# A change to a kernel

A Trainium2 kernel in raw Bass. Each change is traced through the code before it is run; then its result is given, and at the end why.

## The inputs

From the reference program:

~~~python
kernel_name = 'mk_adaln_ffn_d1_seqx_r8_fa4d2c'
_drawn_inputs = setup_inputs
def setup_inputs(seed: int=0):
    np.random.seed(seed)
    _w = jnp.asarray
    def _rec_inputs():
        import jax
        import jax.numpy as jnp
        _rk = jax.random.key(seed)
        x = -0.000125 + 0.9999 * jax.random.normal(jax.random.fold_in(_rk, 1), (128, 32, 512), jnp.float32)
        _lenS = 32 - jax.random.randint(jax.random.fold_in(_rk, 7), (128,), 0, max(1, 32 // 4) + 1, jnp.int32)
        _lenS2 = 32 - jax.random.randint(jax.random.fold_in(_rk, 8), (128,), 0, max(1, 32 // 4) + 1, jnp.int32)
        cond_128 = 0.0061147 + 1.02565 * jax.random.normal(jax.random.fold_in(_rk, 11), (128, 128), jnp.float32)
        fside_S_0 = -0.022604 + 0.987366 * jax.random.normal(jax.random.fold_in(_rk, 12), (32,), jnp.float32)
        return (x, cond_128, fside_S_0)
    x, cond_128, fside_S_0 = _rec_inputs()
    def _L0_cond_setup():
        import jax, jax.numpy as jnp
        import numpy as np
        from jax import lax
        N, C_IN, L = (32, 32, 512)
        C_OUT, K, GROUPS = (32, 9, 4)
        C_DIM, PAD, STRIDE = (128, 4, 1)
        key = jax.random.key(seed)
        k1, k2, k3, k4, k5 = jax.random.split(key, 5)
        x = jax.random.normal(k1, (N, C_IN, L), dtype=jnp.float32)
        c = jax.random.normal(k2, (N, C_DIM), dtype=jnp.float32)
        weight = jax.random.normal(k3, (C_OUT, C_IN // GROUPS, K), dtype=jnp.float32)
        c_weight = jax.random.normal(k4, (C_OUT, C_DIM), dtype=jnp.float32)
        bias = jax.random.normal(k5, (C_OUT,), dtype=jnp.float32)
        return {'x': x, 'c': c, 'weight': weight, 'c_weight': c_weight, 'bias': bias}
    _L0_cond_all = _L0_cond_setup()
    _L0_cond_in = {k: v for k, v in _L0_cond_all.items() if k in ('weight', 'c_weight')}
    del _L0_cond_all
    def _L0_ffn_setup():
        import jax, jax.numpy as jnp
        import numpy as np
        D = 512
        F = 1376
        B, S = (4, 256)
        key = jax.random.key(seed)
        k_x, k_g, k_u, k_d = jax.random.split(key, 4)
        scale = 0.02
        return {'x': jax.random.normal(k_x, (B, S, D), dtype=jnp.float32), 'W_gate': jax.random.normal(k_g, (F, D), dtype=jnp.float32) * scale, 'W_up': jax.random.normal(k_u, (F, D), dtype=jnp.float32) * scale, 'W_down': jax.random.normal(k_d, (D, F), dtype=jnp.float32) * scale}
    _L0_ffn_all = _L0_ffn_setup()
    _L0_ffn_in = {k: v for k, v in _L0_ffn_all.items() if k in ('W_gate', 'W_up', 'W_down')}
    del _L0_ffn_all
    return {'x': x, 'cond_128': cond_128, 'fside_S_0': fside_S_0, 'L0_cond_weight': _L0_cond_in['weight'], 'L0_cond_c_weight': _L0_cond_in['c_weight'], 'L0_ffn_W_gate': _L0_ffn_in['W_gate'], 'L0_ffn_W_up': _L0_ffn_in['W_up'], 'L0_ffn_W_down': _L0_ffn_in['W_down']}
def setup_inputs(seed=0):
    import zlib
    import numpy as np
    out = dict(_drawn_inputs(seed))
    spreads = {}
    factors = {}
    for name, (base, spread) in spreads.items():
        noise = np.random.default_rng([zlib.crc32(name.encode()), seed]).standard_normal(out[name].shape)
        drawn = base * np.exp(spread * noise) if base else spread * noise
        out[name] = jnp.asarray(drawn.astype(out[name].dtype))
    for name, factor in factors.items():
        out[name] = (out[name] * factor).astype(out[name].dtype)
    return out
~~~

## The kernel

This version passes the check below. Parts that the changes do not touch are left out, as marked.

~~~python
from contextlib import ExitStack
import concourse.bass as bass
from concourse import mybir
F32 = mybir.dt.float32
F32R = mybir.dt.float32r
BF16 = mybir.dt.bfloat16
ALU = mybir.AluOpType
ACT = mybir.ActivationFunctionType
P = 128
def adaln_ffn(nc, x, cond, bias, conv_w, ctx_w, w_gate, w_up, w_down, out):
    N, CH, L = x.shape
    _, CG, TAPS = conv_w.shape
    F = w_gate.shape[0]
    G = CH // CG
    PAD = TAPS // 2
    R = P // CG
    KC = L // P
    JJ = P // R
    WB = 4
    STEPS = L // R // WB
    TOK = WB * P
    OB = TOK // N
    FC = -(-F // P)
    HEAD_P = R - PAD
    HEAD0 = HEAD_P * CG
    HALO = TAPS - 1
    QN = HALO + R
    TB0 = (R - HALO) * CG
    ROW = L + PAD
    CPG = STEPS + 1
    LD = 16
# ... lines 32 to 48 left out
    NG = 3
    NNAT = 4
# ... lines 51 to 73 left out
    with ExitStack() as ctx:
        def sb(name, shape, dt=F32, stack=ctx):
            return stack.enter_context(nc.sbuf_tensor(name, shape, dt))
        def sem(name):
            return ctx.enter_context(nc.semaphore(name))
        saved = nc.dram_tensor("saved", [SAVED, P, TOK], F32, kind="Internal").ap()
        g_all = sb("g_all", [P, FC, 2, TOK])
        hc_hi = sb("hc_hi", [P, KINDS, 2, TOK], F32R)
        hc_lo = sb("hc_lo", [P, KINDS, 2, TOK], F32R)
        ring = sb("ring", [P, NS, TOK], F32R)
        with ExitStack() as early:
            x_gate = sb("x_gate", [P, KC, P], F32, early)
            t_all = sb("t_all", [P, 4, 2, P], F32, early)
            up1 = sb("up1", [P, TOK], F32R, early)
            reorder = sb("reorder", [P, P], F32, early)
        g_hi = sb("g_hi", [P, NG, TOK], F32R)
        g_lo = sb("g_lo", [P, NG, TOK], F32R)
        stage = sb("stage", [P, KC, CG, P])
        mix = sb("mix", [P, 5, TOK])
# ... lines 93 to 110 stand in the diff
        win_first = g_all[:, 3:3 + KC, :, :].rearrange("p i a t -> p i (a t)").rearrange("p i (w n) -> p i w n", w=JJ)
        s_first = {K_S1: g_all[:, 7, :, :], K_S2: g_all[:, 8, :, :], K_S3: g_all[:, 10, :, :], K_S4: g_all[:, 9, :, :]}
        blk_first = copy0.rearrange("n (b r c) -> n b r c", b=WB, r=R)
        res = g_all[:, 8:10, :, :].rearrange("p a b t -> p (a b) t")
        ctx_w_rep = res[:, 0, :].rearrange("d (g p o) -> d g p o", g=G, p=R)
# ... lines 116 to 118 left out
        conv_w_t = res[0:CG * TAPS, 1, 384:384 + 3 * CH // 2].bitcast(BF16).rearrange("k (a o) -> k a o", a=3)
        conv_w_nat = res[0:CH, 1, 432:432 + CG * TAPS]
        conv_w_rest = res[0:CG * TAPS, 2, 160:160 + 2 * CH].rearrange("k (a o) -> k a o", a=2)
        ones = res[0:1, 2, 256:256 + P]
        bias_row = res[0:1, 2, 384:384 + G * CG]
        bias_rep = res[0:1, 3, :].rearrange("a (g m) -> a g m", g=G)
        SEL_W = QN + R - 1
        select_f32 = res[0:CG * TAPS, 2, 0:CG * SEL_W // 2]
        select = select_f32.bitcast(BF16).rearrange("k (s c) -> k s c", c=CG)
        banks = [ctx.enter_context(nc.psum_tensor(f"bank{n}", [P, TOK], F32)) for n in range(8)]
        chain_ps = (banks[0], banks[1])
        second_ps, third_ps = banks[2], banks[3]
        xt_ps, conv_ps, gate_ps, up_ps = banks[4:8]
# ... lines 132 to 138 left out
        consts = sem("consts")
# ... lines 140 to 159 left out
        down_loaded = [sem(f"down_loaded{i}") for i in range(NDOWN)]
        down_turned = sem("down_turned")
        down_hi_done = sem("down_hi_done")
        down_made = sem("down_made")
        x_first_loaded = [sem(f"x_first_loaded{i}") for i in range(KC)]
# ... lines 165 to 170 stand in the diff
        t_lo_done = sem("t_lo_done")
        conv_done = sem("conv_done")
        conv_out = sem("conv_out")
        staged = [sem(f"staged{i}") for i in range(KC)]
        s_done = {k: sem(f"s_done{k}") for k in (K_S1, K_S2, K_S3, K_S4)}
# ... lines 176 to 210 left out
        def hc_part(part, kind, q):
            return by_channel(part[:, kind, q, :])
        STAGED = JJ * LD
        def res_at(tt):
            return g_all[:, tt, 0, :]
        def slot_w(s, part, q, w):
            at = (2 * part + q) * P
            return ring[:, s % NS, at:at + w]
        def up1_w(part, q, w):
            at = (2 * part + q) * P
            return up1[:, at:at + w]
        def up1_half(part, w):
            return up1[:, 2 * part * P:2 * (part + 1) * P].rearrange("p (q f) -> p q f", q=2)[:, :, 0:w]
        def slot_half(s, part, w):
            return ring[:, s % NS, 2 * part * P:2 * (part + 1) * P].rearrange("p (q f) -> p q f", q=2)[:, :, 0:w]
        def last_use(s):
            g, n = group_of(s), s - base(group_of(s))
            if n < PRODUCTS:
                f, kind = phase1[n]
                return product_done[kind], FC * g + f + 1
            f, late = (n - PRODUCTS) // 2 % FC, (n - PRODUCTS) // (2 * FC)
# ... lines 232 to 238 stand in the diff
            r0 = (k % 2) * WB * R
            copy(blocks(grp, k)[:, :, :, :], x_place(grp, k // 2)[:, :, r0:r0 + WB * R]
# ... lines 241 to 249 stand in the diff
        def xt(grp):
            return xt_first if grp == 0 else (xt_hi[:], xt_lo[:])
        def xt_bank(grp, k):
            return chain_ps[0] if grp == 0 and k % 2 == 1 else xt_ps
        def conv_bank(grp, k):
            return third_ps if grp == 0 and k % 2 == 0 else conv_ps
        def windows(grp, i):
            return win_first[:, i] if grp == 0 else win
        def terms(w_hi, w_lo, v_hi, v_lo):
            return ((w_hi, v_hi), (w_lo, v_hi), (w_hi, v_lo))
        def ahead(g, m):
# ... lines 261 to 263 left out
            return steps[n] if g + 1 < G and 0 <= n < len(steps) else (None, None)
        def stage_window(queue, grp, i, w):
            queue.dma_start(stage[w * R:(w + 1) * R, i, :, :].rearrange("r o n -> r (o n)"), windows(grp, i)[:, w, :]
                            ).then_inc(staged[i], LD)
        block = ctx.enter_context(nc.Block())
        @block.sync
# ... lines 270 to 279 stand in the diff
                             ).then_inc(x_first_loaded[i], LD)
            def load_nat(f):
                w = width(f)
                for kind in range(2):
                    if 2 * f + kind >= NNAT:
                        sp.wait_ge((gate_turned, up_turned)[kind], f - NNAT // 2 + 1)
                    sp.dma_start(w_nat[0:w, (2 * f + kind) % NNAT, 0:L], (w_gate, w_up)[kind][f * P:f * P + w, :]
                                 ).then_inc(nat_loaded[(2 * f + kind) % NNAT], LD)
            def load_down(f):
                w = width(f)
                if f >= NDOWN:
                    sp.wait_ge(down_turned, f - NDOWN + 1)
                else:
                    sp.wait_ge((gate_turned, up_turned)[f % 2], FC - 1 + f // 2)
                sp.dma_start(down_nat(f)[:, :, 0:w], w_down[:, f * P:f * P + w].rearrange("(q d) f -> d q f", d=P)
                             ).then_inc(down_loaded[f % NDOWN], LD)
            def save_slot(s):
                sp.dma_start(saved[saved_index(s)], ring[:, s % NS, :].bitcast(F32)).then_inc(slot_stored[s % NS], LD)
            def save_products(f):
                for kind in (0, 1, 6, 3, 2, 4, 5):
                    sp.wait_ge(w_made[kind], f + 1)
                    save_slot(product_at(0, f, kind))
            def save_down(f):
                sp.wait_ge(down_made, f + 1)
                for part in range(2):
                    save_slot(down_at(0, f, 0, part))
            def refill(s):
# ... lines 307 to 310 left out
                sp.wait_ge(used, count)
                if is_made(s):
                    sp.wait_ge(slot_stored[s % NS], LD * made_in_slot(s))
                if group_of(new) < 2:
                    first = saved_index(new)
                    sp.wait_ge(slot_stored[first % NS], LD * made_in_slot(first))
                sp.dma_start(ring[:, new % NS, :].bitcast(F32), saved[saved_index(new)]).then_inc(slot_loaded[new % NS], LD)
            def stage_step(grp, k):
                sp.wait_ge(conv_out, CPG * grp + k + 2)
                for w in range(k % 2 * WB, (k % 2 + 1) * WB):
                    stage_window(sp, grp, k // 2, w)
            def load_res(g, tt):
                sp.wait_ge(g_lo_done, UNITS * g + units(g).index((tt, 0)) + 1)
                sp.dma_start(res_at(tt), x[:, g * 2 * OB + tt, :]).then_inc(res_loaded[tt], LD)
            def store_y(g, half):
                for tt in range(half * OB, (half + 1) * OB):
                    sp.wait_ge(y_added, 2 * OB * g + tt + 1)
                    sp.dma_start(out[:, g * 2 * OB + tt, :], res_at(tt)).then_inc(y_stored[tt], LD)
            def stored(g):
                for tt in range(2 * OB):
                    sp.wait_ge(y_stored[tt], LD * (g + 1))
            sp.dma_start(conv_w_nat, conv_w.rearrange("o c k -> o (c k)")).then_inc(small_in, LD)
# ... lines 333 to 348 left out
            for g in range(G):
# ... lines 350 to 372 left out
                if g + 2 < G:
                    sp.wait_ge(x_turned, STEPS * (g + 2))
# ... lines 375 to 390 left out
            for tt in range(2 * OB):
                sp.wait_ge(y_stored[tt], LD * G)
        @block.gpsimd
        def _(pool):
            pool.memset(ident[:], 0.0).then_inc(consts, 1)
            pool.memset(select_f32, 0.0).then_inc(consts, 1)
            pool.memset(tb_hi[:, 0:TB0].bitcast(F32), 0.0).then_inc(consts, 1)
            pool.memset(tb_lo[:, 0:TB0].bitcast(F32), 0.0).then_inc(consts, 1)
            pool.memset(ones, 1.0).then_inc(consts, 1)
            pool.wait_ge(consts, 5)
            pool.affine_select(out=ident[:], in_=ident[:], compare_op=ALU.not_equal, fill=1.0, base=0,
                               pattern=[[-1, P]], channel_multiplier=1).then_inc(consts, 1)
            sel = select[:, R - 1:R - 1 + TAPS, :]
            pool.affine_select(out=sel, in_=sel, compare_op=ALU.not_equal, fill=1.0, base=0,
                               pattern=[[-1, TAPS], [-TAPS, CG]], channel_multiplier=1).then_inc(consts, 1)
            def block_x(grp, k):
                pool.wait_ge(x_first_loaded[k // 2], LD)
                if k > 1:
                    pool.wait_ge(x_turned, k - 1)
# ... lines 410 to 424 left out
            def mix_t_lo(f):
                w = width(f)
                for kind in (K_S3, RAW_B2):
                    s = product_at(0, f, kind)
# ... lines 429 to 434 stand in the diff
            pool.wait_ge(bias_loaded, LD)
            pool.tensor_copy(bias_rep.rearrange("a g (r o) -> a g r o", r=R),
                             bias_row.rearrange("a (g r o) -> a g r o", g=G, r=1).broadcast_to([1, G, R, CG])).then_inc(consts, 1)
            block_x(0, 1)
            block_x(0, 2)
            wrap(0)
            block_x(0, 3)
            block_x(0, 4)
            block_x(0, 5)
            block_x(0, 6)
# ... lines 445 to 450 stand in the diff
            mix_h_first(0)
            mix_h_first(1)
            for g in range(G):
                for f in range(FC):
                    if g == 0 and f + 2 < FC:
                        wrap(f + 2)
# ... lines 457 to 462 stand in the diff
                pe.wait_ge(consts, 7)
                pe.wait_ge(small_in, LD)
                pe.transpose(xt_ps[0:CG * TAPS, 0:CH], conv_w_nat, ident[0:CH, 0:CH]).then_inc(setup_t, 1)
            def turn_ctx():
# ... lines 467 to 469 left out
            def ctx_products(groups):
                pe.wait_ge(ctx_w_ready, 1)
                pe.wait_ge(cond_ready, 1)
                pe.wait_ge(consts, 8)
                if groups[0] > 0:
                    pe.wait_ge(t_lo_done, 1)
                for g in groups:
                    to = ctx_bank(g)[:, g * P:(g + 1) * P]
                    pe.matmul(to, ctx_w_rep[:, g, :, :], cond_t, start=True, stop=False)
                    mm = pe.matmul(to, bias_rep[:, g, :], ones, start=False, stop=True)
                mm.then_inc(ctx_mm, 1)
            def toep_products():
                pe.wait_ge(conv_w_ready, 1)
                for q in range(QN):
                    bank, at = (setup_a, setup_b)[q // (QN // 2)], (q % (QN // 2)) * CH
                    first = QN - 1 - q
                    for n in range(3):
                        mm = pe.matmul(bank[:, at:at + CH], select[:, first:first + R, :], conv_w_t[:, n, :],
                                       start=n == 0, stop=n == 2)
                mm.then_inc(toep_mm, 1)
            def turn_x(grp, k):
                if k == 0:
                    pe.wait_ge(x_blocked_first, 1)
                    pe.wait_ge(conv_w_ready, 1)
                else:
                    pe.wait_ge(x_blocked, k)
                if k > 1:
                    pe.wait_ge(xt_lo_done, k - 1)
                for b in range(WB):
                    mm = pe.transpose(xt_bank(grp, k)[:, b * P:(b + 1) * P], blocks(grp, k)[:, b, :, :], ident[:])
                mm.then_inc(x_turned, 1)
            def reorder_toep():
                pe.wait_ge(toep_done, 2)
                pe.wait_ge(consts, 9)
                pe.wait_ge(xt_lo_done, STEPS)
                pe.wait_ge(g_done[1], 1)
                for grp in range(1, G):
                    to = conv_ps if grp == G - 1 else xt_ps
                    at = (grp - 1) % 2 * QN * CG
                    mm = pe.matmul(to[:, at:at + QN * CG], reorder[:], toep[:, grp, :, :], start=True, stop=True)
                mm.then_inc(toep_mm, 1)
            def conv_head(grp):
                if grp > 1:
                    pe.wait_ge(y_added, 2 * OB * (grp - 1))
                pe.wait_ge(t_lo_done, grp + 1)
                pe.wait_ge(xt_lo_done, STEPS * grp + 1)
                if grp == 1:
# ... lines 517 to 524 stand in the diff
                if grp > 0 or k > 0:
                    pe.wait_ge(conv_out, CPG * grp + k + (grp > 0))
                at = xt_at(grp, k)
                for n, (t, v) in enumerate(terms(ta_hi, ta_lo, *xt(grp))):
                    pe.matmul(bank[:], t[:], v[:, at:at + WB * P], start=n == 0, stop=False)
                cols = (WB if k < STEPS - 1 else WB - 1) * P
                pe.wait_ge(xt_hi_done, STEPS * grp + min(k + 2, STEPS))
                pe.wait_ge(xt_lo_done, STEPS * grp + min(k + 2, STEPS))
                for n, (t, v) in enumerate(terms(tb_hi, tb_lo, *xt(grp))):
                    mm = pe.matmul(bank[:, 0:cols], t[:], v[:, at + P:at + P + cols], start=False, stop=n == 2)
                mm.then_inc(conv_done, 1)
            def turn_gate(f):
# ... lines 537 to 540 left out
                for i in range(KC):
                    mm = pe.transpose(gate_ps[:, i * P:i * P + w], w_nat[0:w, 2 * f % NNAT, PAD + i * P:PAD + (i + 1) * P], ident[0:w, 0:w])
                mm.then_inc(gate_turned, 1)
            def turn_up(f):
# ... lines 545 to 550 left out
                for i in range(KC):
                    mm = pe.transpose(up_ps[:, i * P:i * P + w], w_nat[0:w, (2 * f + 1) % NNAT, PAD + i * P:PAD + (i + 1) * P], ident[0:w, 0:w])
                mm.then_inc(up_turned, 1)
            def down_bank(f):
                return gate_ps if f == 0 else (second_ps, chain_ps[1])[f % 2]
            def turn_down(f):
# ... lines 557 to 566 left out
                for q in range(KC):
                    mm = pe.transpose(down_bank(f)[0:w, q * P:(q + 1) * P], down_nat(f)[:, q, 0:w], ident[:])
                mm.then_inc(down_turned, 1)
            def product(g, f, kind):
                n, w, s = FC * g + f, width(f), product_at(g, f, kind)
                bank = (chain_ps[f % 2], second_ps, chain_ps[f % 2], third_ps, chain_ps[f % 2], chain_ps[f % 2], third_ps)[kind]
# ... lines 573 to 606 left out
                for q in range(2):
                    if f == (1 if g == 0 else 0):
                        pe.wait_ge(hc_done[kind], hc_count(g, q, kind))
                    for t, (wt, hv) in enumerate(terms(slot_w(s, 0, q, w), slot_w(s, 1, q, w), hc_hi[:, kind, q, :], hc_lo[:, kind, q, :])):
                        mm = pe.matmul(bank[0:w, :], wt, hv, start=fresh and q == 0 and t == 0, stop=q == 1 and t == 2,
                                       skip_group_check=not fresh)
                mm.then_inc(product_done[kind], 1)
            def plain(operand, weights, bank, start, done=None):
                w = width(0)
                for q in range(2):
# ... lines 617 to 621 left out
                    for t, (wt, hv) in enumerate(terms(w_hi, w_lo, hc_hi[:, operand, q, :], hc_lo[:, operand, q, :])):
                        mm = pe.matmul(bank[0:w, :], wt, hv, start=start and q == 0 and t == 0, stop=not start and q == 1 and t == 2)
# ... lines 624 to 640 left out
            def down(g, m):
                f, half = units(g)[m]
# ... lines 643 to 650 left out
                if f == 0 and half == 0:
# ... lines 652 to 655 left out
                    if g + 1 < G:
                        pe.wait_ge(conv_out, CPG * (g + 2))
                        pe.wait_ge(xt_lo_done, STEPS * (g + 2))
# ... lines 659 to 664 left out
                for tt in range(OB):
                    at = slice(tt * P, (tt + 1) * P)
                    hi, lo = g_hi[0:w, u % NG, at], g_lo[0:w, u % NG, at]
                    for t, (gs, wd) in enumerate(((hi, wd_hi), (hi, wd_lo), (lo, wd_hi))):
                        mm = pe.matmul(acc(half, tt)[:], gs, wd, start=f == 0 and t == 0, stop=f == FC - 1 and t == 2)
                    if f == FC - 1 and tt < OB - 1:
                        mm.then_inc(y_done, 1)
                mm.then_inc(down_done, 1)
# ... lines 673 to 689 left out
            ctx_products(range(1, G))
# ... lines 691 to 695 left out
            for g in range(G):
                conv = g + 1 < G
                if g > 0:
                    product(g, 0, 0)
                for f in range(1 if g == 0 else 0, FC):
# ... lines 701 to 703 left out
                        turn_up(2)
                    if conv and k == 1:
                        conv_head(g + 1)
                    if g == 0 and k == 0:
                        reorder_toep()
# ... lines 709 to 716 stand in the diff
                        turn_gate(f + 2)
                    if f + 1 < FC:
                        product(g, f + 1, 0)
                    else:
                        if g == 0:
# ... lines 722 to 732 left out
        def _(act):
            def hi(dst, src):
                return act.activation(dst, src, ACT.Copy)
            def split_toep(grp):
                if grp == 0:
                    act.wait_ge(toep_done, 2)
                else:
                    act.wait_ge(conv_done, CPG * grp)
                if grp == 1:
                    act.wait_ge(toep_mm, 2)
# ... lines 743 to 750 stand in the diff
                act.wait_ge(x_turned, STEPS * grp + k + 1)
                at = xt_at(grp, k)
                last = hi(xt(grp)[0][:, at:at + WB * P], x_split_from(grp, k))
                if grp > 0 and k % 2 == 0 and k > 0:
                    last = hi(xt_hi[:, 2 * WB * P:], x_turn[:, 0:P])
                last.then_inc(xt_hi_done, 1)
# ... lines 757 to 761 left out
            def w_raw(f, kind, src):
                s = product_at(0, f, kind)
                take_slot(s)
                hi(slot_half(s, 0, width(f)), src).then_inc(w_hi_done, 1)
            def w_mixed(f, kind):
# ... lines 767 to 769 left out
                hi(slot_half(s, 0, width(f)), t_all[:, T_OF[kind], :, 0:width(f)]).then_inc(w_hi_done, 1)
            def prepare(f, part):
                w = width(f)
                if part == 0:
# ... lines 774 to 777 left out
                    hi(x_gate[:, :, 0:w], gate_ps[:].rearrange("p (i f) -> p i f", i=KC)[:, :, 0:w]).then_inc(gate_kept, 1)
# ... lines 779 to 792 left out
            def split_down(f):
# ... lines 794 to 797 left out
                bank = gate_ps if f == 0 else (second_ps, chain_ps[1])[f % 2]
                hi(ring[0:w, down_at(0, f, 0, 0) % NS, :], bank[0:w, :]).then_inc(down_hi_done, 1)
# ... lines 800 to 821 left out
            def copy_chain(n, f, kind):
                done, to, copied = {0: (product_done[0], copy0, copied0), 2: (product_done[2], copy2, copied2),
# ... lines 824 to 843 left out
            def split_g(g, m):
                f, half = units(g)[m]
# ... lines 846 to 854 left out
                hi(g_hi[0:w, u % NG, :], g_all[0:w, f, half, :]).then_inc(g_hi_done, 1)
            def keep_ctx(n, groups):
                act.wait_ge(ctx_mm, n + 1)
                hi(ctxb[:, groups, :], ctx_bank(n - 1)[:].rearrange("p (g n) -> p g n", g=G)[:, groups, :]).then_inc(ctx_done, 1)
# ... lines 859 to 861 left out
            act.wait_ge(consts, 7)
# ... lines 863 to 866 left out
            hi(toep[:, :, 0:QN // 2, :], setup_a[:, 0:QN // 2 * CH].rearrange("p (q g o) -> p g q o", g=G, o=CG)).then_inc(toep_done, 1)
# ... lines 868 to 870 left out
            hi(cond_t, gate_ps[:, 0:P]).then_inc(cond_ready, 1)
# ... lines 872 to 881 left out
            act.wait_ge(conv_out, CPG)
# ... lines 883 to 899 left out
            for g in range(G):
                conv = g + 1 < G
                if g > 0:
                    copy_chain(FC * g, 0, 0)
                for f in range(1 if g == 0 else 0, FC):
                    n, k = FC * g + f, f - lag(g)
                    more = g == 0 and f + 1 < FC
                    last = f == FC - 1
                    if more:
# ... lines 909 to 915 stand in the diff
                        if g == 0:
# ... lines 917 to 922 stand in the diff
                    if last:
                        split_g(g, 1)
                    if more:
                        prepare(f + 1, 1)
# ... lines 927 to 931 left out
                    if last and g == 0:
# ... lines 933 to 945 left out
        def _(dve):
            def lo(dst, src, hi_part):
                return dve.tensor_tensor(dst, src, hi_part.bitcast(F32), ALU.subtract)
            def copy_ctx_w():
                dve.wait_ge(ctx_mm, 1)
                dve.tensor_copy(ctx_w_rep, up_ps[:, 0:CH].rearrange("d (g a o) -> d g a o", g=G, a=1)
                                .broadcast_to([P, G, R, CG])).then_inc(ctx_w_ready, 1)
            def split_conv_w():
                dve.wait_ge(setup_t, 1)
                for n in range(3):
                    rest = xt_ps[0:CG * TAPS, 0:CH] if n == 0 else conv_w_rest[:, n - 1, :]
                    last = dve.tensor_copy(conv_w_t[:, n, :], rest)
                    if n < 2:
                        last.then_inc(setup_t, 1)
# ... lines 960 to 962 left out
                last.then_inc(conv_w_ready, 1)
            def read_toep():
                dve.wait_ge(toep_mm, 1)
                q0 = QN // 2
                dve.tensor_copy(toep[:, :, q0:QN, :], setup_b[:, 0:q0 * CH].rearrange("p (q g o) -> p g q o", g=G, o=CG)
                                ).then_inc(toep_done, 1)
            def split_toep(grp):
                if grp == 0:
                    dve.wait_ge(toep_done, 2)
                dve.wait_ge(t_hi_done, grp + 1)
                t = [part[:].rearrange("p (q o) -> p q o", o=CG) for part in (ta_lo, ta_hi, tb_lo, tb_hi)]
                if grp == 0:
                    q0 = QN // 2
                    in_bank = [part[:, 0:q0 * CH].rearrange("p (q g o) -> p g q o", g=G, o=CG)[:, grp, :, :] for part in (setup_a, setup_b)]
# ... lines 977 to 982 stand in the diff
            def turn_x(grp, k):
                dve.wait_ge(x_loaded, LD * CG * (KC * (grp - 1) + k // 2 + 1))
                if grp == 1 and k == 0:
# ... lines 986 to 993 stand in the diff
                last = lo(xt(grp)[1][:, at:at + WB * P], x_split_from(grp, k), xt(grp)[0][:, at:at + WB * P])
                if grp > 0 and k % 2 == 0 and k > 0:
                    last = lo(xt_lo[:, 2 * WB * P:], x_turn[:, 0:P], xt_hi[:, 2 * WB * P:])
                last.then_inc(xt_lo_done, 1)
            def w_lo(f, kind, src):
                s, w = product_at(0, f, kind), width(f)
                dve.wait_ge(w_hi_done, w_hi_count(f, kind))
                lo(slot_half(s, 1, w), src, slot_half(s, 0, w)).then_inc(w_made[kind], 1)
            def prepare(f, part):
                w = width(f)
                up = up_ps[:].rearrange("p (i f) -> p i f", i=KC)
                if part == 0:
                    w_lo(f, RAW_A1, x_gate[:, 0:2, 0:w])
                    w_lo(f, RAW_A2, x_gate[:, 2:4, 0:w])
                elif part == 1:
                    if f == 0:
                        dve.wait_ge(w_hi_done, w_hi_count(f, K_S4))
                        lo(up1_half(1, w), up[:, 0:2, 0:w], up1_half(0, w))
# ... lines 1012 to 1020 left out
            def split_down(f):
                w = width(f)
                dve.wait_ge(down_hi_done, f + 1)
                bank = gate_ps if f == 0 else (second_ps, chain_ps[1])[f % 2]
                lo(ring[0:w, down_at(0, f, 0, 1) % NS, :], bank[0:w, :], ring[0:w, down_at(0, f, 0, 0) % NS, :]).then_inc(down_made, 1)
# ... lines 1026 to 1031 stand in the diff
                i = k // 2
                if k % 2 == 0 and grp > 0:
                    dve.wait_ge(staged[(i - 1) % KC], STAGED * (grp if i == 0 else grp + 1))
                dve.wait_ge(conv_done, CPG * grp + k + 2)
                to = windows(grp, i)
                w0, n = (k % 2) * WB, WB if k < STEPS - 1 else WB - 1
                last = dve.tensor_tensor(to[:, w0:w0 + n, :], conv_bank(grp, k)[:, 0:n * P].rearrange("p (w n) -> p w n", w=n),
                                         ctxb[:, grp:grp + 1, :].broadcast_to([P, n, P]), ALU.add)
                if k == STEPS - 1:
                    dve.tensor_tensor(to[0:HEAD0, JJ - 1, :], conv_bank(grp, k)[0:HEAD0, n * P:(n + 1) * P],
# ... lines 1042 to 1047 stand in the diff
                s = {k: by_channel(s_first[k][:, q, :]) for k in s_first}
                if kind == K_S1:
                    dve.wait_ge(staged[q], STAGED)
                    dve.wait_ge(staged[2 + q], STAGED)
                    dve.tensor_tensor(s[K_S1], b1, b2, ALU.add).then_inc(s_done[K_S1], 1)
                elif kind == K_S2:
# ... lines 1054 to 1059 left out
            def mix_h(g, kind, q):
                a1, a2, b1, b2 = (staged_at(half, side, q) for half in range(2) for side in range(2))
                if kind == K_S1:
                    dve.wait_ge(staged[q], STAGED * (g + 1))
                    dve.wait_ge(hc_done[RAW_B2], hc_count(g, q))
                    dve.tensor_tensor(b2, b1, b2, ALU.add).then_inc(s_done[K_S1], 1)
                elif kind == K_S3:
                    dve.wait_ge(staged[q], STAGED * (g + 1))
# ... lines 1068 to 1077 left out
            def split_h(g, kind, q):
                dve.wait_ge(hc_hi_done[kind], hc_count(g, q, kind))
                lo(hc_part(hc_lo, kind, q), hc_source(g, kind, q), hc_part(hc_hi, kind, q)).then_inc(hc_done[kind], 1)
            def split_b1(q):
                dve.wait_ge(hc_hi_done[RAW_B1], q + 1)
                lo(hc_part(hc_lo, RAW_B1, q), staged_at(1, 0, q), hc_part(hc_hi, RAW_B1, q)).then_inc(hc_done[RAW_B1], 1)
            def first_gated(half):
# ... lines 1085 to 1088 left out
                dve.tensor_tensor(g_all[0:w, 0, half, :], up[0:w, :], act[0:w], ALU.mult).then_inc(g_done[half], 1)
            def gate_a(n, f):
# ... lines 1091 to 1094 left out
                dve.tensor_tensor(act_a[0:w], second_ps[0:w, :], copy0[0:w], ALU.add).then_inc(gate_a_done, 1)
            def up_b(n, f):
                dve.wait_ge(copied4, n)
                w = width(f)
                dve.tensor_tensor(copy4[0:w], third_ps[0:w, :], copy4[0:w], ALU.add).then_inc(up_b_done, 1)
# ... lines 1100 to 1115 left out
            def split_g(g, m):
                f, half = units(g)[m]
                w, u = width(f), UNITS * g + m
                dve.wait_ge(g_hi_done, u + 1)
                lo(g_lo[0:w, u % NG, :], g_all[0:w, f, half, :], g_hi[0:w, u % NG, :]).then_inc(g_lo_done, 1)
            def add_residual(g, half):
                for tt in range(OB):
                    at = half * OB + tt
                    dve.wait_ge(res_loaded[at], LD * (g + 1))
                    if tt < OB - 1:
                        dve.wait_ge(y_done, 2 * (OB - 1) * g + (OB - 1) * half + tt + 1)
                    else:
                        dve.wait_ge(down_done, UNITS * g + units(g).index((FC - 1, half)) + 1)
                    dve.tensor_tensor(res_at(at), acc(half, tt)[:], res_at(at), ALU.add).then_inc(y_added, 1)
# ... lines 1130 to 1162 left out
            first_gated(1)
            prepare(1, 2)
            for g in range(G):
                conv = g + 1 < G
                for f in range(1 if g == 0 else 0, FC):
# ... lines 1168 to 1174 stand in the diff
                        read_head(g + 1)
                    if more:
                        prepare(f + 1, 0)
                    if n == 1:
                        mix_h_first(K_S4, 0)
# ... lines 1180 to 1187 stand in the diff
                            split_down(0)
                    if n == 1:
                        split_h(0, K_S4, 0)
                        split_h(0, K_S4, 1)
                    if last:
                        split_g(g, 1)
# ... lines 1194 to 1204 stand in the diff
                for m in range(2, UNITS):
                    split_g(g, m)
                    if g == 0 and m < FC:
                        split_down(m)
                    step, kind = ahead(g, m)
                    for q in range(2):
                        if step == "split":
                            split_h(g + 1, kind, q)
                        elif step == "sum":
# ... lines 1214 to 1234 left out
~~~

## The check

Each version is built for the chip and then run in the instruction-level simulator with its race detector on. The run must end, and the outputs must be finite and agree with the reference within bounds. A version can fail by a data race, a semaphore race, a deadlock, NaN or inf, wrong values, a read of memory that it has not written, or a refusal by the build. The simulator fills memory that was never written with NaN and refuses most reads of bytes that still belong to an earlier tile.

## Change 1, to the kernel above

~~~diff
--- before.py
+++ after.py
@@ -93,18 +93,22 @@
         w_nat = sb("w_nat", [P, NNAT, ROW])
         xt_hi = sb("xt_hi", [P, (2 * WB + 1) * P], F32R)
         xt_lo = sb("xt_lo", [P, (2 * WB + 1) * P], F32R)
-        x_in = sb("x_in", [P, CG, P])
-        x_blk = sb("x_blk", [P, WB, R, CG])
+        x_in = sb("x_in", [P, CG, HALO + P + HALO])
+        x_turn = sb("x_turn", [P, 2 * WB * P])
         win = sb("win", [P, JJ, P])
         head = sb("head", [P, P])
         ctxb = sb("ctxb", [P, G, P])
         toep = sb("toep", [P, G, QN, CG])
-        ta_hi = sb("ta_hi", [P, P], F32R)
-        ta_lo = sb("ta_lo", [P, P], F32R)
-        tb_hi = sb("tb_hi", [P, P], F32R)
-        tb_lo = sb("tb_lo", [P, P], F32R)
+        conv_t = sb("conv_t", [P, 4 * P], F32R)
         ident = sb("ident", [P, P])
         copy0, copy2, copy4, act_a, act_b = (mix[:, n, :] for n in range(5))
+        x_blk = x_turn[:, 0:WB * P].rearrange("n (b r c) -> n b r c", b=WB, r=R)
+        ta_hi, ta_lo, tb_hi, tb_lo = (conv_t[:, n * P:(n + 1) * P] for n in range(4))
+        PAIRED = 1
+        HALF = P // 2
+        pair_even, pair_odd = conv_t[:, 0:P], conv_t[:, HALF:HALF + P]
+        def paired(grp):
+            return grp >= PAIRED
         def down_nat(f):
             return w_nat[:, (f + 2) % NDOWN, 0:L].rearrange("d (q f) -> d q f", q=KC)
         x_first = g_all[:, 0:KC - 1, :, :].rearrange("p i a t -> p i (a t)").rearrange("p i (c l) -> p i c l", c=CG)
@@ -165,6 +169,8 @@
         x_loaded = sem("x_loaded")
         x_blocked = sem("x_blocked")
         x_turned = sem("x_turned")
+        x_padded = sem("x_padded")
+        conv_lo_out = sem("conv_lo_out")
         xt_hi_done = sem("xt_hi_done")
         xt_lo_done = sem("xt_lo_done")
         t_hi_done = sem("t_hi_done")
@@ -232,7 +238,7 @@
             half = late if g == 0 else 1
             return down_done, UNITS * g + units(g).index((f, half)) + 1
         def x_place(grp, i):
-            return x_first[:, i - 1] if grp == 0 and i > 0 else x_in[:]
+            return x_first[:, i - 1] if grp == 0 and i > 0 else x_in[:, :, HALO:HALO + P]
         def blocks(grp, k):
             return blk_first if grp == 0 and k % 2 == 1 else x_blk
         def copy_block(copy, grp, k):
@@ -241,9 +247,8 @@
                  .rearrange("n c (b r) -> n b r c", r=R)).then_inc(x_blocked_first if grp == 0 and k == 0 else x_blocked, 1)
         QUAD = 32
         NB, CQ = P // QUAD, CG // (P // QUAD)
-        x_turn = x_blk[:, :, :, :].rearrange("n b r c -> n (b r c)")
         def x_split_from(grp, k):
-            return xt_bank(grp, k)[:] if grp == 0 else x_turn
+            return xt_bank(grp, k)[:] if grp == 0 else x_turn[:, 0:WB * P]
         def xt_at(grp, k):
             return (k if grp == 0 else k % 2) * WB * P
         xt_first = [part[:, K_S1:, :, :].rearrange("p k q t -> p (k q t)") for part in (hc_hi, hc_lo)]
@@ -270,10 +275,11 @@
         def _(sp):
             def load_x(grp, i):
                 if grp > 0:
+                    size = P + HALO if paired(grp) and i < KC - 1 else P
                     for quad in range(NB):
                         for c in range(CQ):
-                            sp.dma_start(x_in[quad * QUAD:(quad + 1) * QUAD, c::CQ, :],
-                                         x[:, grp * CG + quad * CQ + c, i * P:(i + 1) * P].rearrange("(b n) l -> n b l", b=NB)
+                            sp.dma_start(x_in[quad * QUAD:(quad + 1) * QUAD, c::CQ, HALO:HALO + size],
+                                         x[:, grp * CG + quad * CQ + c, i * P:i * P + size].rearrange("(b n) l -> n b l", b=NB)
                                          ).then_inc(x_loaded, LD)
                     return
                 sp.dma_start(x_place(grp, i), x[:, grp * CG:(grp + 1) * CG, i * P:(i + 1) * P]
@@ -429,6 +435,9 @@
                     pool.wait_ge(w_hi_done, w_hi_count(f, kind))
                     pool.tensor_tensor(slot_half(s, 1, w), t_all[:, T_OF[kind], :, 0:w], slot_half(s, 0, w).bitcast(F32),
                                        ALU.subtract).then_inc(w_made[kind], 1)
+            def pad_x(grp):
+                pool.wait_ge(x_turned, STEPS * grp + STEPS - 2)
+                pool.memset(x_in[:, :, HALO + P:], 0.0).then_inc(x_padded, 1)
             def mix_h_first(q):
                 pool.wait_ge(staged[q], STAGED)
                 pool.tensor_tensor(by_channel(s_first[K_S3][:, q, :]), staged_at(0, 0, q), staged_at(1, 0, q), ALU.subtract).then_inc(s_done[K_S3], 1)
@@ -445,6 +454,7 @@
             block_x(0, 7)
             pool.wait_ge(consts, 8)
             pool.tensor_copy(reorder[:].rearrange("p (m r) -> p m r", r=R), ident[:].rearrange("p (r m) -> p m r", r=R)).then_inc(consts, 1)
+            pool.memset(x_in[:, :, 0:HALO], 0.0).then_inc(consts, 1)
             wrap(1)
             mix_t(0)
             mix_t_lo(0)
@@ -457,6 +467,8 @@
                     if g == 0 and f + 1 < FC:
                         mix_t(f + 1)
                         mix_t_lo(f + 1)
+                    if g + 1 < G and paired(g + 1) and f == STEPS - 1:
+                        pad_x(g + 1)
         @block.tensor
         def _(pe):
             def turn_conv_w():
@@ -517,8 +529,19 @@
                     pe.wait_ge(g_done[1], 1)
                 elif grp > 1:
                     pe.wait_ge(conv_out, CPG * grp)
-                for n, (t, v) in enumerate(terms(tb_hi, tb_lo, *xt(grp))):
-                    mm = pe.matmul(conv_ps[:, 0:P], t[:], v[:, 0:P], start=n == 0, stop=n == 2)
+                if paired(grp):
+                    for n, v in enumerate(xt(grp)):
+                        mm = pe.matmul(conv_ps[:, 0:P], pair_odd, v[:, 2 * WB * P:], start=n == 0, stop=n == 1)
+                else:
+                    for n, (t, v) in enumerate(terms(tb_hi, tb_lo, *xt(grp))):
+                        mm = pe.matmul(conv_ps[:, 0:P], t[:], v[:, 0:P], start=n == 0, stop=n == 2)
+                mm.then_inc(conv_done, 1)
+            def paired_step(grp, k):
+                pe.wait_ge(xt_lo_done, STEPS * grp + k + 1)
+                pe.wait_ge(conv_out, CPG * grp + k + 1)
+                for half, (bank, t) in enumerate(((conv_ps, pair_even), (xt_ps, pair_odd))):
+                    for n, v in enumerate(xt(grp)):
+                        mm = pe.matmul(bank[:], t, v[:, half * WB * P:(half + 1) * WB * P], start=n == 0, stop=n == 1)
                 mm.then_inc(conv_done, 1)
             def conv_step(grp, k):
                 bank = conv_bank(grp, k)
@@ -709,8 +732,10 @@
                     if g == 0 and f == FC - 1:
                         turn_down(0)
                     product(g, f, 2)
+                    if conv and 1 <= k <= STEPS and paired(g + 1):
+                        paired_step(g + 1, k - 1)
                     product(g, f, 3)
-                    if conv and 1 <= k <= STEPS:
+                    if conv and 1 <= k <= STEPS and not paired(g + 1):
                         conv_step(g + 1, k - 1)
                     product(g, f, 4)
                     if g == 0 and f + 2 < FC:
@@ -743,8 +768,20 @@
                     hi(toep[:, 1:G - 1, :, :], xt_ps[:, 0:(G - 2) * QN * CG].rearrange("p (g q o) -> p g q o", g=G - 2, o=CG))
                     hi(toep[:, G - 1, :, :], conv_ps[:, 0:QN * CG].rearrange("p (q o) -> p q o", o=CG)).then_inc(toep_done, 1)
                     act.wait_ge(toep_done, 3)
+                if paired(grp):
+                    for at in (0, P):
+                        last = hi(conv_t[:, at:at + HALF], toep[:, grp:grp + 1, HALO:2 * HALO, :])
+                    last.then_inc(t_hi_done, 1)
+                    return
                 hi(ta_hi[:], toep[:, grp:grp + 1, HALO:QN, :])
                 hi(tb_hi[:, TB0:P], toep[:, grp:grp + 1, 0:HALO, :]).then_inc(t_hi_done, 1)
+            def split_pairs(grp, k):
+                act.wait_ge(conv_done, CPG * grp + (k + 1 if k > 0 else 0))
+                act.wait_ge(x_turned, STEPS * grp + k + 1)
+                last = hi(xt_hi[:, 0:2 * WB * P], x_turn[:])
+                if k == 0:
+                    last = hi(xt_hi[:, 2 * WB * P:], head[:])
+                last.then_inc(xt_hi_done, 1)
             def split_x(grp, k):
                 if grp > 0:
                     act.wait_ge(conv_done, CPG * grp + (k if k >= 2 else 0))
@@ -909,7 +946,7 @@
                         prepare(f + 1, 0)
                     if conv and k == 0:
                         split_toep(g + 1)
-                    if conv and 0 <= k < STEPS:
+                    if conv and 0 <= k < STEPS and not paired(g + 1):
                         split_x(g + 1, k)
                     if last:
                         split_g(g, 0)
@@ -917,6 +954,8 @@
                             split_down(0)
                     copy_chain(n, f, 2)
                     silu_a(n, f)
+                    if conv and 0 <= k < STEPS and paired(g + 1):
+                        split_pairs(g + 1, k)
                     if n == 1:
                         split_h(0, K_S4, 0)
                         split_h(0, K_S4, 1)
@@ -977,6 +1016,9 @@
                     lo(t[0][:, 0:q0 - HALO, :], in_bank[0][:, HALO:q0, :], t[1][:, 0:q0 - HALO, :])
                     lo(t[0][:, q0 - HALO:, :], in_bank[1][:, :, :], t[1][:, q0 - HALO:, :])
                     lo(t[2][:, R - HALO:, :], in_bank[0][:, 0:HALO, :], t[3][:, R - HALO:, :]).then_inc(t_lo_done, 1)
+                elif paired(grp):
+                    part = [conv_t[:, at:at + HALF].rearrange("p (q o) -> p q o", o=CG) for at in (0, HALF)]
+                    lo(part[1], toep[:, grp, HALO:2 * HALO, :], part[0]).then_inc(t_lo_done, 1)
                 else:
                     lo(t[0], toep[:, grp, HALO:QN, :], t[1])
                     lo(t[2][:, R - HALO:, :], toep[:, grp, 0:HALO, :], t[3][:, R - HALO:, :]).then_inc(t_lo_done, 1)
@@ -986,8 +1028,24 @@
                     dve.wait_ge(x_turned, STEPS)
                 else:
                     dve.wait_ge(xt_lo_done, STEPS * grp + k)
-                l0 = k % 2 * WB * R
-                dve.transpose(x_turn, x_in[:, :, l0:l0 + WB * R].rearrange("p m (w r) -> p w m r", r=R)).then_inc(x_turned, 1)
+                l0 = HALO + k % 2 * WB * R
+                if paired(grp):
+                    if k == 0:
+                        dve.wait_ge(consts, 10)
+                        dve.transpose(head[:], x_in[:, :, 0:R].rearrange("p m (w r) -> p w m r", r=R))
+                    if k == STEPS - 1:
+                        dve.wait_ge(x_padded, grp - PAIRED + 1)
+                for half in range(2 if paired(grp) else 1):
+                    at = l0 + half * HALO
+                    last = dve.transpose(x_turn[:, half * WB * P:(half + 1) * WB * P],
+                                         x_in[:, :, at:at + WB * R].rearrange("p m (w r) -> p w m r", r=R))
+                last.then_inc(x_turned, 1)
+            def split_pairs(grp, k):
+                dve.wait_ge(xt_hi_done, STEPS * grp + k + 1)
+                last = lo(xt_lo[:, 0:2 * WB * P], x_turn[:], xt_hi[:, 0:2 * WB * P])
+                if k == 0:
+                    last = lo(xt_lo[:, 2 * WB * P:], head[:], xt_hi[:, 2 * WB * P:])
+                last.then_inc(xt_lo_done, 1)
             def split_x(grp, k):
                 dve.wait_ge(xt_hi_done, STEPS * grp + k + 1)
                 at = xt_at(grp, k)
@@ -1026,6 +1084,12 @@
             def read_head(grp):
                 dve.wait_ge(ctx_done, 1 if grp == 0 else 2)
                 dve.wait_ge(conv_done, CPG * grp + 1)
+                if paired(grp):
+                    rows = slice(HEAD0 - HALF, HALF)
+                    dve.tensor_tensor(head[HEAD0:P, :], conv_ps[rows, 0:P], ctxb[rows, grp, :], ALU.add).then_inc(conv_lo_out, 1)
+                    dve.wait_ge(conv_lo_out, (2 * STEPS + 1) * (grp - PAIRED) + 1)
+                    dve.tensor_tensor(head[HEAD0:P, :], conv_ps[HEAD0:P, 0:P], head[HEAD0:P, :], ALU.add).then_inc(conv_out, 1)
+                    return
                 dve.tensor_tensor(head[HEAD0:P, :], conv_ps[HEAD0:P, 0:P], ctxb[HEAD0:P, grp, :],
                                   ALU.add).then_inc(conv_out, 1)
             def read_conv(grp, k):
@@ -1042,6 +1106,24 @@
                                       ctxb[0:HEAD0, grp, :], ALU.add)
                     dve.wait_ge(conv_out, CPG * grp + 1)
                     last = dve.tensor_copy(to[HEAD0:P, JJ - 1, :], head[HEAD0:P, :])
+                last.then_inc(conv_out, 1)
+            def read_pairs(grp, k):
+                i = k // 2
+                if k % 2 == 0:
+                    dve.wait_ge(staged[(i - 1) % KC], STAGED * (grp if i == 0 else grp + 1))
+                dve.wait_ge(conv_done, CPG * grp + k + 2)
+                lower, upper = slice(0, HALF), slice(HALF, P)
+                halves = ((conv_ps, lower, upper), (xt_ps, upper, lower))
+                w0 = k % 2 * WB
+                to = [windows(grp, i)[mine, w0:w0 + WB, :] for _, mine, _ in halves]
+                for n, (bank, mine, other) in enumerate(halves):
+                    dve.tensor_tensor(to[n], bank[other, :].rearrange("p (w n) -> p w n", w=WB),
+                                      ctxb[other, grp:grp + 1, :].broadcast_to([HALF, WB, P]), ALU.add).then_inc(conv_lo_out, 1)
+                for n, (bank, mine, other) in enumerate(halves):
+                    dve.wait_ge(conv_lo_out, (2 * STEPS + 1) * (grp - PAIRED) + 2 * k + n + 2)
+                    last = dve.tensor_tensor(to[n], bank[mine, :].rearrange("p (w n) -> p w n", w=WB), to[n], ALU.add)
+                if k == STEPS - 1:
+                    last = dve.tensor_copy(windows(grp, i)[HEAD0:P, JJ - 1, :], head[HEAD0:P, :])
                 last.then_inc(conv_out, 1)
             def mix_h_first(kind, q):
                 a1, a2, b1, b2 = (staged_at(half, side, q) for half in range(2) for side in range(2))
@@ -1168,7 +1250,7 @@
                     n, k = FC * g + f, f - lag(g)
                     more = g == 0 and f + 1 < FC
                     last = f == FC - 1
-                    if conv and 0 <= k < STEPS:
+                    if conv and 0 <= k < STEPS and (k == 0 or not paired(g + 1)):
                         turn_x(g + 1, k)
                     gate_a(n, f)
                     if conv and k == 1:
@@ -1180,8 +1262,10 @@
                         mix_h_first(K_S4, 1)
                     if conv and k == 0:
                         split_toep(g + 1)
+                    if conv and 1 <= k <= STEPS and paired(g + 1):
+                        read_pairs(g + 1, k - 1)
                     if conv and 0 <= k < STEPS:
-                        split_x(g + 1, k)
+                        (split_pairs if paired(g + 1) else split_x)(g + 1, k)
                     if last:
                         split_g(g, 0)
                         if g == 0:
@@ -1194,11 +1278,13 @@
                     if more:
                         prepare(f + 1, 1)
                         prepare(f + 1, 2)
-                    if conv and 1 <= k <= STEPS:
+                    if conv and 1 <= k <= STEPS and not paired(g + 1):
                         read_conv(g + 1, k - 1)
                     up_b(n, f)
                     if last and g == 0:
                         split_down(1)
+                    if conv and 0 <= k < STEPS - 1 and paired(g + 1):
+                        turn_x(g + 1, k + 1)
                     up_a(n, f)
                     gated(n, f, 1)
                     gated(n, f, 0)
~~~

### Trace

1. Hunks in order.
   - Allocations: `x_in` rows grow to 8+128+8 = 144. `x_blk` becomes the first half of `x_turn` (1024 columns). The four Toeplitz tiles become slices of `conv_t`. `pair_even`, `pair_odd` and `paired` are new, and groups 1 to 3 are paired.
   - Semaphores `x_padded` and `conv_lo_out` are added.
   - `x_place` and `x_split_from` follow the new layouts.
   - `load_x` moves 136 columns for i < 3.
   - Pool: `pad_x`, plus a memset of the left halo (`consts` reaches 10).
   - PE: paired head and `paired_step`, using `conv_ps` and `xt_ps`, moved before product 3.
   - ACT: paired `split_toep`, and `split_pairs` after `silu_a`.
   - DVE: paired `split_toep`, `turn_x`, `split_pairs`, `read_head`, `read_pairs`. `turn_x(k+1)` moves to the end of iteration k.

2. Constants: CG=8, TAPS=9, R=16, STEPS=8, HALO=8, QN=24, CPG=9, HEAD0=96, HALF=64. SBUF grows by 512 bytes (`x_in`) and 2048 bytes (`x_turn`) per partition. NS and KINDS are in omitted lines, so the total cannot be formed.

3. Is the algebra right? The old code gives output r of window w from inputs 16w+r to 16w+r+8. Column q of `toep` holds tap pin+8-q, so `HALO:2 * HALO` is outputs 0..7, and their inputs 0..15 fit in one block. ACT writes the high part at columns 0:64 and 128:192; DVE writes the low part at 64:128. `pair_even` is therefore [hi, lo] and `pair_odd` is [lo, hi]. Adding the two 64-row halves of a bank gives (hi+lo)·(xhi+xlo). The block at offset 0 fills rows 0:64 of the window, and the block at offset 8 fills rows 64:128. This agrees with `halves`.

4. Head: `x_in[:, :, 0:R]` holds positions -8..7, so `pair_odd` gives outputs l = -4..3. Outputs l=0..3 are the high rows 96:128 and the low rows 32:64. `slice(HEAD0 - HALF, HALF)` is 32:64. `ctxb` repeats over r, so reading it at the other rows is harmless.

5. Are all columns of `x_in` written? Left: `pool.memset(x_in[:, :, 0:HALO], 0.0)` is the tenth `consts` increment, and DVE waits for 10 before the head transpose. Odd k reads up to column 72+8+64 = 144. For i=0..2 the load fills 8:144, with source end at most 256+136 = 392. For i=3 it fills 8:136 and `pad_x` fills 136:144. `pad_x` waits for `x_turned` at 8·grp+6, so steps 0..5 have read the old halo. Step 7 waits for `x_padded`, 1 for group 1 and 3 for group 3. Step 6 reads only 8:80, so its missing wait does no harm.

6. Can Pool's wait stall others? The schedule needs k=8 by f=10, so the lag is at most 2. `turn_x` step 5 runs at DVE iteration k=4, f at most 6. Pool's mixing for f+1 comes before `pad_x` in iteration 7, and its next work is for f+2 = 10 and f+1 = 9, which DVE iteration 6 does not need. No cycle shows.

7. Buffer reuse in `x_turn`, `xt_hi`, `xt_lo`. Except at step 0 of group 1, which waits `x_turned` 8, `turn_x` k waits `xt_lo_done` 8·grp+k, behind both the ACT and DVE reads of the previous step. `split_pairs` at k=1 waits `conv_done` 9·grp+2 (head and step 0); at k=7, 9·grp+8; at k=0, 9·grp, the end of the previous group. Each overwrite follows its last PE read. DVE's low part follows `xt_hi_done`.

8. PE order. `paired_step(0)` waits `conv_out` 9·grp+1, which `read_head` gives after the head matmul. Step 7 waits 9·grp+8, given by `read_pairs(6)`. DVE then waits `conv_done` 9·grp+9. At iteration k, DVE runs `read_pairs(k-1)`, then `split_pairs(k)`, then `turn_x(k+1)`. ACT runs `split_pairs(k)` after `silu_a`, needing PE step k-1, which stands after product 2 and needs `read_pairs(k-2)` and DVE's `split_pairs(k-1)`. The chain advances. SP's load order is in omitted lines, but each turn still falls between the same two reads as before.

9. Is `xt_ps` free? In group 1 it held the reordered Toeplitz data. `conv_head` waits `t_lo_done` 2, behind ACT's reads. Later groups wait `y_added`, and `down` waits `conv_out` 9·(g+2) before starting its accumulators. `conv_ps` follows the same waits. PE cannot rewrite either bank while DVE reads it, because step k waits for the previous `conv_out`. The Trainium skill warns that such same-bank overlap is an error; these waits keep it away.

10. `conv_lo_out` gets 1+16 = 17 per group. Head waits 17·(grp-1)+1. Step 0 waits +2 and +3; step 3, +8 and +9; step 7, +16 and +17. These match one DVE stream. They also guard the same-engine read after write, which the Trainium skill says needs a semaphore.

11. `read_conv` had `dve.wait_ge(conv_out, CPG * grp + 1)` before copying `head`; `read_pairs` drops it. Can the copy read a stale head? PE step 7 waits for `conv_out` 9·grp+8, which includes the head increment, and DVE waits for that step's `conv_done`. Ordered through PE.

12. At k=7 the second addition writes `win[64:128, 4:8, :]` and the copy then overwrites rows 96:128 of window 7. The old writes were disjoint. Is this a race? Both are DVE writes in program order on a queue the Trainium skill calls strict FIFO, with a drain between ops, and neither reads the other's result. The copy's value should remain. How the detector treats it is not certain.

13. Operand rules. The first additions read PSUM and SBUF at the same partitions and write another quadrant-aligned range (starts 0, 32, 64, 96). The second additions take one PSUM input and one SBUF input. Matmul outputs are 128 or 512 fp32 columns, within a bank. Shapes agree: [64,4,128], and [128,128] for the head transpose.

14. Group 0: `ta_hi` to `tb_lo` are disjoint quarters of `conv_t`. Group 1 overwrites them only after `conv_done` 9. `x_place(0, 0)` reads and writes the same shifted columns.

15. Weighing: no certain failure was found. The riskiest new access is the overlapping window-7 write, closed by DVE order. The reuse of `xt_ps` is closed by `pe.wait_ge(conv_out, CPG * grp + k + 1)`. Unseen SP order and SBUF size leave some doubt. The forecast is a pass.

Verdict before the run: it passes the check (chance of passing: 77 in 100).

### Result

The version failed with a data race.

~~~text
RaceCondition: Single-core race (core 0)
WRITE(win) without proper synchronization with prior op WRITE(win) which is DVE instruction #228, but this WRITE is only synchronized with DVE instructions through #226.
Prior Instruction I-8176 : DVE TensorTensor wait:S[conv_lo_out]>=17 out=[dt.float32@win_set+66048:[[1024, 64], [1, 512]]] in=[dt.float32@bank4_set+32768:[[512, 64], [1, 512]], dt.float32@win_set+66048:[[1024, 64], [1, 512]]] op=AluOpType.add 
Current Instruction I-8177 : DVE TensorCopy out=[dt.float32@win_set+99200:[[1024, 32], [1, 128]]] in=[dt.float32@head_set+12288:[[128, 32], [1, 128]]]  update:S[conv_out]++1
~~~

## Trying a fix

Step 12 found this overlap but trusted DVE order. I-8176 is the second addition on win[64:128, 4:8, :], I-8177 the head copy; the wait at 17 covers only #226, not #228. The copy needs a wait on that addition's completion: an eighteenth conv_lo_out increment, so both group strides become 18.

~~~diff
--- before.py
+++ after.py
@@ -1088,5 +1088,5 @@
                     rows = slice(HEAD0 - HALF, HALF)
                     dve.tensor_tensor(head[HEAD0:P, :], conv_ps[rows, 0:P], ctxb[rows, grp, :], ALU.add).then_inc(conv_lo_out, 1)
-                    dve.wait_ge(conv_lo_out, (2 * STEPS + 1) * (grp - PAIRED) + 1)
+                    dve.wait_ge(conv_lo_out, (2 * STEPS + 2) * (grp - PAIRED) + 1)
                     dve.tensor_tensor(head[HEAD0:P, :], conv_ps[HEAD0:P, 0:P], head[HEAD0:P, :], ALU.add).then_inc(conv_out, 1)
                     return
@@ -1121,7 +1121,9 @@
                                       ctxb[other, grp:grp + 1, :].broadcast_to([HALF, WB, P]), ALU.add).then_inc(conv_lo_out, 1)
                 for n, (bank, mine, other) in enumerate(halves):
-                    dve.wait_ge(conv_lo_out, (2 * STEPS + 1) * (grp - PAIRED) + 2 * k + n + 2)
+                    dve.wait_ge(conv_lo_out, (2 * STEPS + 2) * (grp - PAIRED) + 2 * k + n + 2)
                     last = dve.tensor_tensor(to[n], bank[mine, :].rearrange("p (w n) -> p w n", w=WB), to[n], ALU.add)
                 if k == STEPS - 1:
+                    last.then_inc(conv_lo_out, 1)
+                    dve.wait_ge(conv_lo_out, (2 * STEPS + 2) * (grp - PAIRED + 1))
                     last = dve.tensor_copy(windows(grp, i)[HEAD0:P, JJ - 1, :], head[HEAD0:P, :])
                 last.then_inc(conv_out, 1)
~~~

The copy now waits for 18, 36 and 54 in groups 1 to 3, each reached by the addition just before it. The earlier waits keep their offsets within a group of 18, and only DVE uses this semaphore, so no deadlock arises. The copy still gives the one conv_out increment. No space is added. What remains is a later fault in groups 2 and 3, or wrong values, that the first race hid; a pass is likely. Chance of passing: 85 in 100.

The patched version passed the check.

The run confirms that the added order satisfies the check in all three paired groups, with no later fault in groups 2 and 3 and no wrong values; the patched version was not run on a chip. The patch cures the fault the check reported and keeps the whole change. It adds one increment and one wait per paired group. Another mend, not run, would keep the writes disjoint as `read_conv` does, by leaving rows `HEAD0:P` of window 7 out of the second addition.

## Why change 1 failed

The rule comes from the message: two overlapping writes on VectorE need a wait or an explicit drain that covers the first one's completion, and program order does not count. Before the change the writes were disjoint, so no wait was needed.

For the chip, the Trainium skill's page "VectorE: DVE Perf Modes" gives a model of held instructions: the outputs start at partitions 64 and 96, in different quadrants, so by that model the copy starts only when the add has finished. Harm there is unlikely even without the patch; the added wait states the order without resting on that model.

The trace in hindsight. Step 12 reached the right lines but argued from an order that the check does not accept: "Both are DVE writes in program order on a queue the Trainium skill calls strict FIFO, with a drain between ops". It took issue order and the drain for completion order, then left the detector's view "not certain". That skill describes the drain as a gap between starts, and not as a fence that makes data visible.

The printed code showed the difference. The diff itself puts `conv_lo_out` between the first and second additions on the same engine. The earlier `read_conv` kept its writes apart at the last step: `n` is `WB - 1`, rows `0:HEAD0` of window 7 come from one add and `HEAD0:P` from the copy. Step 12 noted "The old writes were disjoint" and asked "Is this a race?", but did not look for a wait that covers the second addition.

Step 15 then called the write "closed by DVE order". Step 10's count of 17 per group is right, yet it also showed that the second additions give `conv_lo_out` no increment that the copy could wait for. Step 11 holds for the read of `head`, but does not cover the second addition's write.

To carry over. When two writes on the VectorE queue overlap, as after a rewrite of writes that were disjoint, look for a wait before the second that covers the first one's completion, directly or through another engine; this checker did not accept program order for that pair.
